# A change to a kernel

A Trainium2 kernel in raw Bass. Each change is traced through the code before it is run; then its result is given, and at the end why.

## The inputs

The reference program's inputs, by name, type and shape:

~~~text
x: float32 [4, 512, 512]
fside_BxS2xS2_0: float32 [4, 512, 512]
ctx_1024: float32 [4, 512, 256]
L0_attn_w_qa: float32 [512, 384]
L0_attn_q_norm_w: float32 [384]
L0_attn_w_qb: float32 [384, 3072]
L0_attn_w_kva: float32 [512, 192]
L0_attn_kv_norm_w: float32 [128]
L0_attn_w_kvb: float32 [128, 4096]
L0_attn_w_o: float32 [2048, 512]
L0_ffn_router_w: float32 [8, 512]
L0_ffn_w1: float32 [8, 512, 128]
L0_ffn_w2: float32 [8, 128, 512]
L0_ffn_w3: float32 [8, 512, 128]
~~~

## The kernel

This version passes the check below. Parts that the changes do not touch are left out, as marked.

~~~python
import concourse.bass as bass
from concourse import mybir
from contextlib import ExitStack
import math
B, L, D = 4, 512, 512
P = 128
TB = L // P
NT = B * TB
DC = D // P
H, DN, DR, DV = 16, 128, 64, 128
QL, KVL = 384, 128
QC = QL // P
AW = QL + KVL + DR
NPAIR = B * H // 2
# ... lines 15 to 20 left out
def decoder_layer(nc, x, fside, ctxw, w_qa, q_norm_w, w_qb, w_kva, kv_norm_w, w_kvb, w_o,
# ... lines 22 to 24 left out
    RMAX = bass.bass_isa.ReduceOp.max
    es = ExitStack()
    def sem(name):
        return es.enter_context(nc.semaphore(name))
    def at(t, off, n):
        return t[:, off:off + n] if isinstance(off, int) else t[:, bass.ds(off, n)]
    x1_dram = nc.dram_tensor("x_after_attention", (B, L, D), fp32, kind="Internal").ap()
    with es:
        ident16 = es.enter_context(nc.sbuf_tensor("ident16", [P, P], fp16))
# ... lines 34 to 40 stand in the diff
        amax = scal[:, 8:13]
        amx = scal[:, 13:18]
        ainv = scal[:, 18:23]
        uk = scal[:, 23:24]
        sc_exp = scal[:, 24:25]
        sc_y = scal[:, 25:26]
        sc_kr = scal[:, 26:27]
        ua2 = scal[:, 27:29]
# ... lines 49 to 54 stand in the diff
        place = [0]
        def take(cols, dt=fp32):
            words = cols if dt in (fp32, u32) else (cols + 1) // 2
            a = arena[:, place[0]:place[0] + words]
            place[0] += words
# ... lines 60 to 62 left out
        WQ = take(2 * QC * H * DN, fp16)
        WR = take(2 * QC * H * DR, fp16)
        early_free = place[0]
        WO = take(2 * H * D, fp16)
# ... lines 67 to 69 left out
        CT_N, CN_N, KR_N = 2 * (QC + 1) * L, 2 * TB * KVL, 3 * L
# ... lines 71 to 76 left out
        XA = take(TB * D)
# ... lines 78 to 83 left out
        XT = take(D)
# ... lines 85 to 104 left out
        SO = arena[:, early_free:early_free + H * D]
        place[0] = fixed
        SB = take(QC * H * (DN + DR))
        SK = take(H * (DN + DV))
        HB = take(2 * 2 * QC * DN, fp16)
# ... lines 110 to 113 left out
        HO = take(2 * 2 * D, fp16)
        HBT = take(2 * 2 * QC * P, fp16)
        HKT = take(2 * 2 * 2 * P, fp16)
        assert place[0] <= prepared
        const_made = sem("const_made")
        tab_in = sem("tab_in")
        wa_in, wb_in, wk_in, wo_in, nw_in = (sem(n) for n in ("wa_in", "wb_in", "wk_in", "wo_in", "nw_in"))
        normed = sem("normed")
# ... lines 122 to 127 stand in the diff
        hw_qh, hw_ql, hw_oh, hw_ol = sem("hw_qh"), sem("hw_ql"), sem("hw_oh"), sem("hw_ol")
        dve_set = sem("dve_set")
        xt_in, ln_stat, ln_agg, ln_var, ln_rstd, xn_made, xn_hi, xn_lo = (
            sem(n) for n in ("xt_in", "ln_stat", "ln_agg", "ln_var", "ln_rstd", "xn_made", "xn_hi", "xn_lo"))
        xn_t, xn_te, qa_mm, kv_mm, sq_done, sv_made, srq_made = (
            sem(n) for n in ("xn_t", "xn_te", "qa_mm", "kv_mm", "sq_done", "sv_made", "srq_made"))
        cf_made, ch_hi, ch_lo, kr_own, kr_made, cn_made, ct_t, kr_t, ct_te, kr_te = (
            sem(n) for n in ("cf_made", "ch_hi", "ch_lo", "kr_own", "kr_made", "cn_made", "ct_t", "kr_t", "ct_te", "kr_te"))
        srq_pow = sem("srq_pow")
        s_mm, s_max, s_bias, s_exp, s_rc, s_hi, s_lo, pt_t, pt_te = (
            sem(n) for n in ("s_mm", "s_max", "s_bias", "s_exp", "s_rc", "s_hi", "s_lo", "pt_t", "pt_te"))
        s_r4 = sem("s_r4")
        pv_mm, o_hi, o_lo, qn_mm, qn_hi, qn_lo = (sem(n) for n in ("pv_mm", "o_hi", "o_lo", "qn_mm", "qn_hi", "qn_lo"))
        r_mm, r_rot, r_sum, r_hi, r_split, r_th, r_tl, r_teh, r_tel = (
            sem(n) for n in ("r_mm", "r_rot", "r_sum", "r_hi", "r_split", "r_th", "r_tl", "r_teh", "r_tel"))
        y_mm, y_added, xa_in, xa_out = sem("y_mm"), sem("y_added"), sem("xa_in"), sem("xa_out")
        TRI = ((0, 0), (0, 1), (1, 0))
        S_BANKS, T_BANK, O_BANK, Y_BANK, Q_BANK, R_BANK, P_BANK = (0, 1), 2, 3, 4, 5, 6, 7
# ... lines 146 to 151 left out
        def rows_of(par, first, n, rows, tile):
            v = at(arena16, place_of(par) + first, n).rearrange("p (a q) -> p a q", a=rows)
            return v[:, :, tile * P:(tile + 1) * P] if isinstance(tile, int) else v[:, :, bass.ds(tile * P, P)]
        def part_ct(par, tile):
            return rows_of(par, 0, CT_N, 2 * (QC + 1), tile)
# ... lines 157 to 160 left out
        def ct(par, hl, chunk, tok, n):
            return at(arena16, place_of(par) + ((hl * 4 + chunk) * L + tok), n)
        def cn(par, hl, tile):
            return at(arena16, place_of(par) + (CT_N + (hl * TB + tile) * P), P)
        def kr(par, kind, tok, n):
            return at(arena16, place_of(par) + (CT_N + CN_N + kind * L + tok), n)
        def wq(hl, chunk, head):
            return at(WQ, (hl * QC + chunk) * H * DN + head * DN, DN)
        def wr(hl, chunk, pair):
            return at(WR, (hl * QC + chunk) * H * DR + pair * 2 * DR, 2 * DR)
        def wo(hl, head):
            return at(WO, head * (2 * D) + hl * D, D)
        def ot(gpar, hl, head, tok, n):
            return at(OT, gpar * (2 * GH * L) + head * L + (hl * GH) * L + tok, n)
        def qn(h, hl, tok, n):
            return QN[:, (h * 2 + hl) * L + tok:(h * 2 + hl) * L + tok + n]
        def qr(par, kind, tok, n):
            return QR[:, (par * 3 + kind) * L + tok:(par * 3 + kind) * L + tok + n]
        def pt(hp, hl, kt, q, n):
            o = ((hp * 2 + hl) * TB + kt) * L + q
            return PT[:, o:o + n]
        def walk(eng, pair):
# ... lines 183 to 188 left out
            with eng.Fori(3, 12) as d:
# ... lines 190 to 192 left out
            with eng.Fori(12, 15) as d:
# ... lines 194 to 202 left out
        XALL_AT = XA_AT - (B - 1) * TB * D
        XALL = arena[:, XALL_AT:XALL_AT + NT * D]
        place[0] = 0
        WF = [take(TB * D) for _ in range(2)]
        WC = [take(TB * INNER) for _ in range(2)]
# ... lines 208 to 212 left out
        NX = [take(TB * D) for _ in range(2)]
        HF = [take(TB * D) for _ in range(2)]
        WSB = [take(D) for _ in range(1)]
        assert place[0] <= XALL_AT
        place[0] = XALL_AT + NT * D
        ones = take(P)
        SG = [take(TB * INNER) for _ in range(2)]
        AG = [take(TB * INNER) for _ in range(2)]
# ... lines 221 to 226 left out
        RT = take(DC * E)
        sm = [take(100) for _ in range(2)]
        AMT = [t[:, 0:32] for t in sm]
        AM = [t[:, 32:40] for t in sm]
        SS, RS = [t[:, 40:44] for t in sm], [t[:, 44:48] for t in sm]
        XM, WM = [t[:, 48:52] for t in sm], [t[:, 52:56] for t in sm]
        IV = [t[:, 56:60] for t in sm]
        q6, qmv, qcar = sm[0][:, 60:84], sm[1][:, 60:68], sm[1][:, 68:69]
        qeps, qrs = sm[1][:, 70:74], sm[1][:, 74:78]
        place[0] = moe
        MXT = take(D)
        XT32, XTB = take(D), take(D, bf16)
        MSG = take(E * FF)
        MH = take(E * FF, bf16)
        MHT = take(E * FF, bf16)
        ms = take(100)
# ... lines 243 to 246 left out
        (wf_in, wc_in, w1_in, w3_in, w2_in, rw_in, w_cast) = (
            sem(n) for n in ("wf_in", "wc_in", "w1_in", "w3_in", "w2_in", "rw_in", "w_cast"))
        x_in = [sem(f"x_in{b}") for b in range(B - 1)]
        late_const = sem("late_const")
        q_stat, q_agg, q_var, q_rstd, q_norm = (sem(n) for n in ("q_stat", "q_agg", "q_var", "q_rstd", "q_norm"))
        c_t, c_max, c_own, c_pow, c_diag, c_bc = (sem(n) for n in ("c_t", "c_max", "c_own", "c_pow", "c_diag", "c_bc"))
        x_q, x_t, x_te, w_q, w_t, w_te = (sem(n) for n in ("x_q", "x_t", "x_te", "w_q", "w_t", "w_te"))
        qx_r, qw_r, v_diag, v_bc, v_own, l_mm, l_out = (
            sem(n) for n in ("qx_r", "qw_r", "v_diag", "v_bc", "v_own", "l_mm", "l_out"))
        w_row, s_row, w_scaled, qx_c, qw_c, x_own, w_own = (
            sem(n) for n in ("w_row", "s_row", "w_scaled", "qx_c", "qw_c", "x_own", "w_own"))
        act_s, act_m, wsb_made, x2_made = sem("act_s"), sem("act_m"), sem("wsb_made"), sem("x2_made")
        rt_t, rt_made = sem("rt_t"), sem("rt_made")
        m_stat, m_agg, m_var, m_rstd, m_norm, m_t, m_t32, m_tb = (
            sem(n) for n in ("m_stat", "m_agg", "m_var", "m_rstd", "m_norm", "m_t", "m_t32", "m_tb"))
        m_sc, m_own, m_dz, m_ez, m_w = (sem(n) for n in ("m_sc", "m_own", "m_dz", "m_ez", "m_w"))
        m_x, m_silu, m_h, m_ht, m_hte, m_y, m_out, y_out = (
            sem(n) for n in ("m_x", "m_silu", "m_h", "m_ht", "m_hte", "m_y", "m_out", "y_out"))
        LIN = ((D, 0), (INNER, 1))
        def batch_of(r, u):
            return (r * 2 + (u + B - 1)) & (B - 1)
        def layer_of(r, l, u):
            return r * 4 + (l * 2 + u)
        def xall(n):
            return at(XALL, n * D, D)
        def later_sync(sp):
# ... lines 273 to 280 left out
            for l in range(2):
                for u in range(2):
                    load_weights(u, l, batch_of(0, u))
# ... lines 284 to 287 left out
            for b in range(B - 1):
                sp.dma_start(at(XALL, b * TB * D, TB * D).rearrange("p (t n) -> p t n", t=TB),
# ... lines 290 to 296 left out
            for l in range(2):
                for u in range(2):
                    load_weights(u, l, batch_of(1, u), layer_of(0, l, u))
            with sp.Fori(0, NT) as n:
                sp.wait_ge(m_out, n + 1)
                sp.dma_start(out.rearrange("b l n -> (b l) n")[bass.ds(n * P, P), :], xall(n)).then_inc(y_out, 16)
            sp.wait_ge(y_out, 16 * NT)
        def later_pool(pool):
            pool.wait_ge(y_added, NPAIR)
            pool.memset(ones, 1.0).then_inc(late_const, 1)
            with pool.Fori(0, B // 2) as r:
                for u in range(2):
                    pool.wait_ge(q_var, r * 2 + u + 1)
                    pool.tensor_tensor(qrs, qeps, half, ALU.pow).then_inc(q_rstd, 1)
                for wid, l in LIN:
                    nc_ = wid // P
                    for u in range(2):
                        pool.wait_ge(c_max, layer_of(r, l, u) + 1)
                        pool.tensor_tensor(SS[u][:, 0:nc_], AM[u][:, 0:nc_], phalf[:, 0:nc_], ALU.pow).then_inc(c_pow, 1)
                    for u in range(2):
                        li = layer_of(r, l, u)
                        W = WF[u] if l == 0 else WC[u]
                        pool.wait_ge(s_row, li + 1)
                        for t in range(TB):
# ... lines 321 to 326 stand in the diff
                                pool.wait_ge(act_s, (r * 2 + u) * TB + t + 1)
                                pool.tensor_tensor(AG[u][:, t * INNER:(t + 1) * INNER],
                                                   SG[u][:, t * INNER:(t + 1) * INNER],
                                                   HF[u][:, t * D + INNER:(t + 1) * D], ALU.mult).then_inc(act_m, 1)
            pool.wait_ge(l_out, B * 2 * TB)
# ... lines 332 to 342 stand in the diff
            act.wait_ge(w1_in, DC * 16)
            act.activation(W1B, W1S, ACT.Copy).then_inc(w_cast, 1)
            act.wait_ge(w3_in, DC * 16)
            act.activation(W3B, W3S, ACT.Copy).then_inc(w_cast, 1)
            def quantised(r, l, u, kind):
                wid, li = LIN[l][0], layer_of(r, l, u)
# ... lines 349 to 351 left out
                rows = (NX[u] if l == 0 else AG[u]) if kind == 0 else HF[u]
                for t in range(TB):
                    act.wait_ge(made, li * TB + t + 1)
                    act.activation(QX[u][:, t * D:t * D + wid], rows[:, t * stride:t * stride + wid], ACT.Copy,
# ... lines 356 to 361 left out
            def silu(r, u):
                for t in range(TB):
                    act.wait_ge(l_out, layer_of(r, 0, u) * TB + t + 1)
                    act.activation(SG[u][:, t * INNER:(t + 1) * INNER], HF[u][:, t * D:t * D + INNER], ACT.Silu)\
                        .then_inc(act_s, 1)
            with act.Fori(0, B // 2) as r:
                for l in range(2):
                    for u in range(2):
                        wid, li = LIN[l][0], layer_of(r, l, u)
# ... lines 371 to 375 left out
                    for u in range(2):
                        act.wait_ge(w_row, layer_of(r, l, u) + 1)
# ... lines 378 to 398 left out
            with act.Fori(1, NT - 1) as n:
# ... lines 400 to 402 left out
            silus(NT - 1)
            evac(NT - 2)
            evac(NT - 1)
        def later_dve(dve):
# ... lines 407 to 414 left out
            def norm_batch(r, u):
                s = r * 2 + u
                X = at(XALL, batch_of(r, u) * TB * D, TB * D)
                for t in range(TB):
                    last = dve.bn_stats(q6[:, 6 * t:6 * t + 6], xall(batch_of(r, u) * TB + t))
# ... lines 420 to 426 left out
                dve.tensor_scalar(qeps, qmv.rearrange("p (t a) -> p t a", a=2)[:, :, 1], 1e-5, None, ALU.add)\
                    .then_inc(q_var, 1)
                dve.wait_ge(q_rstd, s + 1)
                for t in range(TB):
                    dve.tensor_scalar(NX[u][:, t * D:(t + 1) * D], xall(batch_of(r, u) * TB + t),
                                      qmv[:, 2 * t:2 * t + 1], qrs[:, t:t + 1], ALU.subtract, ALU.mult)\
                        .then_inc(q_norm, 1)
            def scales(r, l, u):
                wid, li = LIN[l][0], layer_of(r, l, u)
# ... lines 436 to 438 left out
                for t in range(2 * TB):
                    a = (TB + t if t < TB else t - TB) * 4
                    dve.wait_ge(c_t, li * 2 * TB + t + 1)
                    dve.tensor_reduce(AMT[u][:, a:a + c], banks[4 * u + t % 2][:, 0:wid].rearrange("p (c q) -> p c q", c=c),
                                      AX.X, ALU.max, apply_absolute_value=True).then_inc(c_bc, 1)
                dve.wait_ge(c_bc, li * 2 * TB + 2 * TB)
                for k in range(2):
                    last = dve.tensor_reduce(am[:, 4 * k:4 * k + c],
                                             AMT[u][:, 16 * k:16 * k + 16].rearrange("p (t c) -> p c t", c=4)[:, 0:c],
                                             AX.X, ALU.max)
# ... lines 449 to 460 left out
            def quantise(r, l, u, kind):
                wid, li = LIN[l][0], layer_of(r, l, u)
                vlink = chain(*((x_own, w_own)[kind], li, (4, 3)[kind]))
                src = (NX[u] if l == 0 else AG[u]) if kind == 0 else (WF[u] if l == 0 else WC[u])
                dst, sc, made = ((src, XM[u], x_q), (HF[u], WM[u], w_q))[kind]
                m3 = src.rearrange("p (t n) -> p t n", t=TB)
# ... lines 467 to 475 left out
                vlink(dve.tensor_reduce(sc, d3[:, :, 0:wid], AX.X, ALU.max, apply_absolute_value=True))
                vlink(dve.tensor_scalar(sc, sc, 1e-6, 1.0 / QMAX, ALU.max, ALU.mult))
                vlink(dve.reciprocal(iv, sc))
                for t in range(TB):
                    dve.tensor_scalar(d3[:, t, 0:wid], d3[:, t, 0:wid], iv[:, t:t + 1], ROUND,
                                      ALU.mult, ALU.add).then_inc(made, 1)
# ... lines 482 to 486 left out
            def clip(r, l, u, kind):
                wid, li = LIN[l][0], layer_of(r, l, u)
# ... lines 489 to 492 left out
            def outputs(r, l, u):
                li = layer_of(r, l, u)
                dve.wait_ge(wsb_made, li + 1)
                dve.wait_ge(qw_r, li * TB + TB)
                for t in range(TB):
                    dve.wait_ge(l_mm, li * TB + t + 1)
# ... lines 499 to 505 stand in the diff
            dve.wait_ge(late_const, 1)
            with dve.Fori(0, B // 2) as r:
                for u in range(2):
                    if u == 1:
                        for b in range(B - 1):
                            dve.wait_ge(x_in[b], 16)
                    norm_batch(r, u)
                for l in range(2):
# ... lines 514 to 517 left out
                    clip(r, l, 0, 0)
                    quantise(r, l, 0, 1)
                    clip(r, l, 1, 0)
                    quantise(r, l, 1, 1)
                    clip(r, l, 0, 1)
                    clip(r, l, 1, 1)
# ... lines 524 to 540 stand in the diff
                link(dve.tensor_copy(SCO, banks[1][:, 0:E]))
                dve.memset(mcar2, 0.0)
                link(dve.max(MX, SCO))
                dve.tensor_tensor(DZ, MX[:, 1:2], MX[:, 0:1], ALU.subtract).then_inc(m_dz, 1)
                link(dve.max_index(IX, MX, SCO))
                link(dve.tensor_copy(IXF, IX))
                dve.wait_ge(m_ez, n + 1)
                link(dve.tensor_scalar(DEN, EZ, 1.0, None, ALU.add))
                link(dve.reciprocal(P1, DEN))
                link(dve.tensor_tensor(P2, P1, EZ, ALU.mult))
                dve.tensor_scalar(WV, IOTA, IXF[:, 0:1], P1, ALU.is_equal, ALU.mult)
                dve.tensor_scalar(WV2, IOTA, IXF[:, 1:2], P2, ALU.is_equal, ALU.mult).then_inc(m_w, 1)
                dve.wait_ge(m_w, 2 * n + 1)
                dve.tensor_tensor(WV, WV, WV2, ALU.add).then_inc(m_w, 1)
            def gate(n):
                dve.wait_ge(m_silu, n + 1)
                dve.wait_ge(m_w, 2 * n + 2)
                if not (isinstance(n, int) and n == 0):
                    dve.wait_ge(m_ht, n)
                for e in range(E):
                    o = (e % 4) * FF
                    last = dve.scalar_tensor_tensor(out=MH[:, e * FF:(e + 1) * FF],
                                                    in0=banks[4 + e // 4][:, o:o + FF], scalar=WV[:, e:e + 1],
                                                    in1=MSG[:, e * FF:(e + 1) * FF], op0=ALU.mult, op1=ALU.mult)
                last.then_inc(m_h, 1)
            def add_out(n):
                dve.wait_ge(m_y, n + 1)
                dve.tensor_tensor(xall(n), banks[7][:, :], xall(n), ALU.add).then_inc(m_out, 1)
            dve.wait_ge(late_const, 2)
            dve.wait_ge(rt_t, 1)
            dve.tensor_copy(RT, banks[7][:, 0:DC * E]).then_inc(rt_made, 1)
            norm(0)
# ... lines 573 to 584 stand in the diff
        def later_pe(pe):
            def channels(r, l, u):
                wid, li = LIN[l][0], layer_of(r, l, u)
                W, src = (WF[u], NX[u]) if l == 0 else (WC[u], AG[u])
                pe.wait_ge(wf_in if l == 0 else wc_in, 32 * r + 32)
                if l == 1:
                    pe.wait_ge(l_out, (li - 1) * TB)
                for t in range(2 * TB):
# ... lines 593 to 596 left out
                    for q in range(wid // P):
                        a = (W if t < TB else src)[:, (t % TB) * wid + q * P:(t % TB) * wid + (q + 1) * P]
                        last = pe.transpose(banks[4 * u + t % 2][:, q * P:(q + 1) * P], a, identf[:, :])
                    last.then_inc(c_t, 1)
            def spread(r, l, u):
                wid, li = LIN[l][0], layer_of(r, l, u)
# ... lines 603 to 606 left out
            def quantised_t(r, l, u, kind):
                wid, li = LIN[l][0], layer_of(r, l, u)
# ... lines 609 to 620 left out
            def layer(r, l, u):
                c, li = LIN[l][0] // P, layer_of(r, l, u)
# ... lines 623 to 625 left out
                for t in range(TB):
                    if t >= 2:
                        pe.wait_ge(l_out, li * TB + t - 1)
# ... lines 629 to 633 left out
            with pe.Fori(0, B // 2) as r:
# ... lines 635 to 645 left out
            pe.wait_ge(x2_made, B)
# ... lines 647 to 651 left out
            def front(n):
                pe.wait_ge(m_norm, n + 1)
                if not (isinstance(n, int) and n == 0):
                    pe.wait_ge(m_t32, n)
                for q in range(DC):
                    last = pe.transpose(banks[0][:, q * P:(q + 1) * P], MXT[:, q * P:(q + 1) * P], identf[:, :])
                last.then_inc(m_t, 1)
            def router(n):
                pe.wait_ge(m_t32, n + 1)
                for q in range(DC):
                    last = pe.matmul(banks[1][:, 0:E], XT32[:, q * P:(q + 1) * P], RT[:, q * E:(q + 1) * E],
                                     start=(q == 0), stop=(q == DC - 1))
                last.then_inc(m_sc, 1)
            def up(n):
                pe.wait_ge(m_tb, n + 1)
                if not (isinstance(n, int) and n == 0):
                    pe.wait_ge(m_h, n)
# ... lines 669 to 693 left out
            with pe.Fori(1, NT - 1) as n:
# ... lines 695 to 699 left out
            up(NT - 1)
            hidden_t(NT - 2)
            down(NT - 2)
            hidden_t(NT - 1)
            down(NT - 1)
        block = es.enter_context(nc.Block())
        @block.sync
        def _(sp):
            def load_xa(b):
                src = x[b] if isinstance(b, int) else x[bass.ds(b, 1)].rearrange("a l n -> (a l) n")
                sp.dma_start(XA.rearrange("p (t n) -> p t n", t=TB),
                             src.rearrange("(t p) n -> p t n", p=P)).then_inc(xa_in, 16)
# ... lines 712 to 720 left out
            sp.dma_start(SB.rearrange("p (c n) -> p c n", c=QC),
                         w_qb.rearrange("(c p) n -> p c n", p=P)).then_inc(wb_in, 16)
            sp.dma_start(SO.rearrange("p (h n) -> p h n", h=H),
                         w_o.rearrange("(h p) n -> p h n", p=P)).then_inc(wo_in, 16)
            def load_xt(n):
# ... lines 726 to 728 left out
                src = xf[n * P:(n + 1) * P, :] if isinstance(n, int) else xf[bass.ds(n * P, P), :]
                sp.dma_start(XT, src).then_inc(xt_in, 16)
            def store_xa(b):
                sp.wait_ge(y_added, 8 * b + 8)
                dst = x1_dram[b] if isinstance(b, int) else x1_dram[bass.ds(b, 1)].rearrange("a l n -> (a l) n")
# ... lines 734 to 738 left out
            with sp.Fori(1, 3) as b:
# ... lines 740 to 749 left out
        def _(pool):
            pool.memset(half, -0.5).then_inc(const_made, 1)
# ... lines 752 to 763 left out
            def prep_rstd(n):
                pool.wait_ge(ln_var, n + 1)
                pool.tensor_tensor(rstd, veps, half[:, 0:1], ALU.pow).then_inc(ln_rstd, 1)
            def prep_norm(n):
                pool.wait_ge(sv_made, n + 1)
                pool.tensor_tensor(srq, sv, half[:, 0:2], ALU.pow).then_inc(srq_pow, 1)
# ... lines 770 to 773 left out
            def rope_sum(i):
                pool.wait_ge(r_rot, i + 1)
                pool.tensor_tensor(RT1, RT1, RT2, ALU.add).then_inc(r_sum, 1)
            def rope_split(i):
                pool.wait_ge(r_hi, i + 1)
                v = RH.rearrange("p (a k d) -> p a k d", k=2, d=DR)
                pool.tensor_tensor(RL.rearrange("p (a d) -> p a d", d=DR),
                                   RT1.rearrange("p (a d) -> p a d", d=DR), v[:, :, 0, :], ALU.subtract)\
# ... lines 782 to 796 left out
            pool.wait_ge(amax_done, 1)
            pool.partition_all_reduce(amx[:, 0:3], amax[:, 0:3], P, RMAX).then_inc(amax_all, 1)
            for n in range(TB):
                if n + 1 < TB:
                    prep_rstd(n + 1)
# ... lines 802 to 807 stand in the diff
            later_pool(pool)
        @block.scalar
        def _(act):
            act.preload_act_table_set("exp_and_others")
            def split_head(h, hp):
                if not (isinstance(h, int) and h < 2):
                    act.wait_ge(hw_t, 2 * h - 2)
                B3 = SB.rearrange("p (c h n) -> p c h n", c=QC, h=H)
                src = B3[:, :, h:h + 1, :] if isinstance(h, int) else B3[:, :, bass.ds(h, 1), :]
                src = src.rearrange("p c a n -> p c (a n)")
                act.activation(HB[:, hp * 768:hp * 768 + 384].rearrange("p (c n) -> p c n", c=QC),
                               src[:, :, 0:DN], ACT.Copy, scale=ainv[:, 3:4])
                R3 = WR[:, 0:QC * H * DR].rearrange("p (c n) -> p c n", c=QC)
                dst = R3[:, :, h * DR:(h + 1) * DR] if isinstance(h, int) else R3[:, :, bass.ds(h * DR, DR)]
                act.activation(dst, src[:, :, DN:DN + DR], ACT.Copy, scale=ainv[:, 3:4])
                for kv in range(2):
                    last = act.activation(HK[:, hp * 512 + kv * 256:hp * 512 + kv * 256 + P],
                                          at(SK, h * 256 + kv * P, P), ACT.Copy, scale=ainv[:, 1 + kv:2 + kv])
                last.then_inc(hw_hi, 1)
            def split_out(h, hp):
                if not (isinstance(h, int) and h < 2):
                    act.wait_ge(hw_o, h - 1)
                act.activation(HO[:, hp * 1024:hp * 1024 + D], at(SO, h * D, D), ACT.Copy,
                               scale=ainv[:, 4:5]).then_inc(ho_hi, 1)
# ... lines 832 to 834 left out
            def head_products(h, hp):
                act.wait_ge(hw_q, h + 1)
                q3 = WQ[:, 0:QC * H * DN].rearrange("p (c n) -> p c n", c=QC)
                act.activation(q3[:, :, bass.ds(h * DN, DN)], banks[2 + 4 * hp][:, 0:384].rearrange("p (c n) -> p c n", c=QC),
# ... lines 839 to 841 left out
            def all_heads():
                act.wait_ge(units, 2)
                split_head(0, 0)
                split_head(1, 1)
                split_out(0, 0)
                split_out(1, 1)
                transposed(0, 0)
                with act.Fori(0, H // 2 - 1) as hh:
                    for hp in range(2):
                        transposed(hh * 2 + (hp + 1), 1 - hp)
                        split_head(hh * 2 + (hp + 2), hp)
                        head_products(hh * 2 + hp, hp)
                        split_out(hh * 2 + (hp + 2), hp)
                with act.Fori(H // 2 - 1, H // 2) as hh:
                    transposed(hh * 2 + 1, 1)
                    head_products(hh * 2, 0)
                    head_products(hh * 2 + 1, 1)
# ... lines 859 to 892 left out
            def pt_evac(i, g):
# ... lines 894 to 899 left out
                src = bank16[T_BANK].rearrange("p (l k q) -> p l k q", l=2, k=TB)
                act.activation(dst[:, :, 0:k + 1, k * P:(k + 1) * P], src[:, :, 0:k + 1, :],
# ... lines 902 to 948 left out
            act.wait_ge(units, 1)
            act.activation(WA[:, 0:DC * AW], SA, ACT.Copy, scale=ainv[:, 0:1]).then_inc(wa_hi, 1)
            prep_te(0, T_BANK)
            for n in range(TB):
# ... lines 953 to 959 left out
                if n < QC:
                    act.wait_ge(wb_in, 16)
                    act.wait_ge(nw_in, 32)
                    w = SB[:, n * 3072:(n + 1) * 3072]
# ... lines 964 to 974 left out
        def _(dve):
# ... lines 976 to 980 left out
            def units_of_latents():
                dve.wait_ge(amax_all, 1)
                own(dve.tensor_scalar(amx[:, 0:3], amx[:, 0:3], 1e-30, None, ALU.max))
                own(dve.reciprocal(ainv[:, 0:3], amx[:, 0:3]))
                own(dve.tensor_tensor(uk, amx[:, 0:1], amx[:, 1:2], ALU.max))
                own(dve.reciprocal(ainv[:, 1:2], uk))
                own(dve.tensor_scalar(sc_kr, ainv[:, 1:2], amx[:, 0:1], None, ALU.mult))
                own(dve.tensor_scalar(ua2[:, 0:1], amx[:, 0:1], amx[:, 0:1], 1.0 / QL, ALU.mult, ALU.mult))
                dve.tensor_scalar(ua2[:, 1:2], amx[:, 0:1], amx[:, 0:1], 1.0 / KVL, ALU.mult, ALU.mult)\
                    .then_inc(units, 1)
                dve.wait_ge(units, 1)
                dve.wait_ge(wa_hi, 1)
                dve.scalar_tensor_tensor(out=WA[:, DC * AW:2 * DC * AW], in0=SA, scalar=ainv[:, 0:1],
                                         in1=WA[:, 0:DC * AW], op0=ALU.mult, op1=ALU.subtract).then_inc(wa_lo, 1)
            def units_of_heads():
                dve.wait_ge(amax_all, 2)
                own(dve.tensor_scalar(amx[:, 3:5], amx[:, 3:5], 1e-30, None, ALU.max))
                own(dve.reciprocal(ainv[:, 3:5], amx[:, 3:5]))
                own(dve.tensor_scalar(sc_exp, uk, amx[:, 3:4], 1.0 / math.sqrt(DN + DR), ALU.mult, ALU.mult))
                dve.tensor_scalar(sc_y, amx[:, 2:3], amx[:, 4:5], 1.0 / PSCALE, ALU.mult, ALU.mult).then_inc(units, 1)
            def split_head(h, hp):
                dve.wait_ge(hw_hi, h + 1)
                B3 = SB.rearrange("p (c h n) -> p c h n", c=QC, h=H)
                src = B3[:, :, h:h + 1, :] if isinstance(h, int) else B3[:, :, bass.ds(h, 1), :]
                src = src.rearrange("p c a n -> p c (a n)")
# ... lines 1006 to 1027 stand in the diff
            def head_products(h, hp):
                dve.wait_ge(hw_qh, h + 1)
                q3 = WQ[:, 0:QC * H * DN].rearrange("p (c n) -> p c n", c=QC)
                q3l = WQ[:, QC * H * DN:].rearrange("p (c n) -> p c n", c=QC)
                dve.tensor_tensor(q3l[:, :, bass.ds(h * DN, DN)], banks[2 + 4 * hp][:, 0:384].rearrange("p (c n) -> p c n", c=QC),
                                  q3[:, :, bass.ds(h * DN, DN)], ALU.subtract).then_inc(hw_ql, 1)
                dve.wait_ge(hw_oh, h + 1)
                dve.tensor_tensor(wo(1, h), banks[3 + 4 * hp][:, :], wo(0, h), ALU.subtract).then_inc(hw_ol, 1)
            def all_heads():
# ... lines 1037 to 1051 stand in the diff
                    head_products(hh * 2 + 1, 1)
            def prep_ln(n):
                if isinstance(n, int) and n < TB:
                    dve.wait_ge(xa_in, 16)
                    src = XA[:, n * D:(n + 1) * D]
                else:
                    dve.wait_ge(xt_in, 16 * (n - TB) + 16)
                    src = XT
                dve.bn_stats(st6, src).then_inc(ln_stat, 1)
# ... lines 1061 to 1064 left out
                dve.tensor_scalar(veps, mv[:, 1:2], 1e-5, None, ALU.add).then_inc(ln_var, 1)
            def prep_xn(n):
                dve.wait_ge(ln_rstd, n + 1)
                src = XA[:, n * D:(n + 1) * D] if isinstance(n, int) and n < TB else XT
                dve.tensor_scalar(XN, src, mv[:, 0:1], rstd, ALU.subtract, ALU.mult).then_inc(xn_made, 1)
            def prep_lo(n):
                dve.wait_ge(xn_hi, n + 1)
                dve.tensor_tensor(XH[:, D:2 * D], XN, XH[:, 0:D], ALU.subtract).then_inc(xn_lo, 1)
            def prep_var(n):
                dve.wait_ge(sq_done, n + 1)
                dve.tensor_scalar(sv[:, 0:1], ssq[:, 0:1], ua2[:, 0:1], 1e-6, ALU.mult, ALU.add)
                dve.tensor_scalar(sv[:, 1:2], ssq[:, 1:2], ua2[:, 1:2], 1e-6, ALU.mult, ALU.add).then_inc(sv_made, 1)
# ... lines 1077 to 1079 left out
            def prep_rope(n, tile):
                ps = banks[Y_BANK]
                dve.wait_ge(sq_done, n + 1)
                cos = at(ROPE, tile * 2 * DR, DR)
                sin0 = at(ROPE, (TB + tile) * 2 * DR, DR // 2)
                sin1 = at(ROPE, (TB + tile) * 2 * DR + DR // 2, DR // 2)
# ... lines 1086 to 1090 left out
            def prep_rope_sum(n):
                dve.wait_ge(kr_own, 4 * n + 1)
                dve.tensor_tensor(KF[:, 0:DR], KF[:, 0:DR], KF[:, DR:2 * DR], ALU.add).then_inc(kr_own, 1)
# ... lines 1094 to 1100 left out
                dve.tensor_tensor(KN[:, DR:P], KF[:, DR:2 * DR], KN[:, 0:DR], ALU.subtract).then_inc(kr_made, 1)
            def prep_split(n):
# ... lines 1103 to 1108 left out
                dve.tensor_tensor(CH[:, 512:1024], CF, CH[:, 0:512], ALU.subtract).then_inc(ch_lo, 1)
# ... lines 1110 to 1116 left out
            def row_max(G, g):
                n = ((g & 3) + 1) * P
                dve.wait_ge(s_mm, G + 1)
                dve.tensor_reduce(NEGM[:, g % 2:g % 2 + 1], banks[S_BANKS[g % 2]][:, 0:n], AX.X, ALU.max,
                                  negate=True).then_inc(s_max, 1)
            def normalise(G, g):
# ... lines 1123 to 1134 left out
                dve.scalar_tensor_tensor(out=lo, in0=p, scalar=R4[:, k:k + 1], in1=hi, op0=ALU.mult,
                                         op1=ALU.subtract).then_inc(s_lo, 1)
            def out_lo(Hd, gpar, slot):
                dve.wait_ge(o_hi, Hd + 1)
                dve.tensor_tensor(ot(gpar, 1, slot, 0, L), banks[O_BANK][:, :], ot(gpar, 0, slot, 0, L),
                                  ALU.subtract).then_inc(o_lo, 1)
            def qn_lo_(Hd, h):
                dve.wait_ge(qn_hi, Hd + 1)
                dve.tensor_tensor(qn(h, 1, 0, L), banks[Q_BANK][:, :], qn(h, 0, 0, L), ALU.subtract).then_inc(qn_lo, 1)
# ... lines 1144 to 1161 left out
            def add_y(q):
                dve.wait_ge(y_mm, q + 1)
                dve.wait_ge(xa_in, 16 * (q >> 3) + 16)
                xa = at(XA, (q & 3) * D, D)
                dve.scalar_tensor_tensor(out=xa, in0=banks[Y_BANK][:, :], scalar=sc_y, in1=xa, op0=ALU.mult,
                                         op1=ALU.add).then_inc(y_added, 1)
# ... lines 1168 to 1210 left out
            def largest(dst, src):
                return dve.tensor_reduce(dst, src, AX.X, ALU.max, apply_absolute_value=True)
# ... lines 1213 to 1220 left out
            k3 = SK.rearrange("p (h n) -> p h n", h=H)
            dve.tensor_reduce(amax[:, 1:2], k3[:, :, 0:DN], AX.XY, ALU.max, apply_absolute_value=True)
            dve.tensor_reduce(amax[:, 2:3], k3[:, :, DN:DN + DV], AX.XY, ALU.max, apply_absolute_value=True)\
# ... lines 1224 to 1226 left out
            for n in range(TB):
# ... lines 1228 to 1237 left out
                if n >= 1:
                    dve.wait_ge(normed, n)
                    last = largest(amaxq[:, n - 1:n], SB[:, (n - 1) * 3072:n * 3072])
# ... lines 1241 to 1243 left out
            largest(amax[:, 4:5], SO).then_inc(amax_done, 1)
# ... lines 1245 to 1257 left out
        def _(pe):
# ... lines 1259 to 1272 left out
            def multiply_head(h, hp):
# ... lines 1274 to 1284 left out
                pe.wait_ge(ho_lo, h + 1)
# ... lines 1286 to 1289 left out
            def all_heads():
# ... lines 1291 to 1294 left out
                with pe.Fori(1, H // 2 - 1) as hh:
                    for hp in range(2):
                        transpose_head(hh * 2 + (hp + 1), 1 - hp)
                        multiply_head(hh * 2 + hp, hp)
                with pe.Fori(H // 2 - 1, H // 2) as hh:
                    transpose_head(hh * 2 + 1, 1)
                    multiply_head(hh * 2, 0)
                    multiply_head(hh * 2 + 1, 1)
# ... lines 1303 to 1330 left out
            def rope_mm(i, prep=None):
# ... lines 1332 to 1337 left out
                for t in range(TB):
                    k = 0
                    for c in range(QC):
                        for a, b in TRI:
                            last = pe.matmul(banks[R_BANK][:, t * P:(t + 1) * P], ct(bp, a, c, t * P, P),
                                             wr(b, c, i & 7), start=(k == 0), stop=(k == 3 * QC - 1))
# ... lines 1344 to 1362 left out
            def nope_mm(i, h):
# ... lines 1364 to 1369 left out
                for c in range(QC):
                    for a, b in TRI:
                        last = pe.matmul(banks[Q_BANK][:, :], wq(a, c, (i & 7) * 2 + h), ct(bp, b, c, 0, L),
                                         start=(k == 0), stop=(k == 3 * QC - 1))
                        k += 1
                last.then_inc(qn_mm, 1)
            def scores(i, j, g):
# ... lines 1377 to 1387 left out
                pe.matmul(bank[:, 0:n], qn(h, 0, q, P), ct(bp, 0, QC, 0, n), start=True, stop=False)
                pe.matmul(bank[:, 0:n], qn(h, 0, q, P), ct(bp, 1, QC, 0, n), start=False, stop=False)
                pe.matmul(bank[:, 0:n], qn(h, 1, q, P), ct(bp, 0, QC, 0, n), start=False, stop=False)
# ... lines 1391 to 1393 left out
            def probs_t(i, g):
# ... lines 1395 to 1398 left out
                for hl in range(2):
                    for kt in range(k + 1):
                        o = (g % 2) * 1024 + hl * L + kt * P
                        last = pe.transpose(bank16[T_BANK][:, (hl * 4 + kt) * P:(hl * 4 + kt + 1) * P], PH[:, o:o + P],
# ... lines 1403 to 1472 left out
                    pe.wait_ge(kr_te, n)
                prep_t2(n, None, O_BANK)
                if n + 1 < TB:
                    prep_mm(n + 1)
            all_heads()
# ... lines 1478 to 1483 stand in the diff
            nope_mm(0, 0)
            walk(pe, pair)
            for g in (6, 7):
                probs_t(NPAIR - 1, g)
            values(NPAIR - 1, 1)
# ... lines 1489 to 1523 left out
~~~

## The check

Each version is built for the chip and then run in the instruction-level simulator with its race detector on. The run must end, and the outputs must be finite and agree with the reference within bounds. A version can fail by a data race, a semaphore race, a deadlock, NaN or inf, wrong values, a read of memory that it has not written, or a refusal by the build. The simulator fills memory that was never written with NaN and refuses most reads of bytes that still belong to an earlier tile.

## Change 1, to the kernel above

~~~diff
--- before.py
+++ after.py
@@ -34,7 +34,7 @@
         identb = es.enter_context(nc.sbuf_tensor("identb", [P, P], bf16))
         identf = es.enter_context(nc.sbuf_tensor("identf", [P, P], fp32))
         maskb = es.enter_context(nc.sbuf_tensor("maskb", [P, P], bf16))
-        scal = es.enter_context(nc.sbuf_tensor("scal", [P, 40], fp32))
+        scal = es.enter_context(nc.sbuf_tensor("scal", [P, 44], fp32))
         banks = [es.enter_context(nc.psum_tensor(f"bank{i}", [P, 512], fp32)) for i in range(8)]
         half = scal[:, 0:4]
         phalf = scal[:, 4:8]
@@ -49,6 +49,7 @@
         eone = scal[:, 29:30]
         zerof = scal[:, 30:31]
         qnw, knw = scal[:, 34:37], scal[:, 37:38]
+        heads_carry = scal[:, 38:42]
         amaxq = scal[:, 31:34]
         ARENA = 52200
         arena = es.enter_context(nc.sbuf_tensor("arena", [P, ARENA], fp32))
@@ -122,6 +123,8 @@
         amax_done, amax_all, units = sem("amax_done"), sem("amax_all"), sem("units")
         wa_hi, wa_lo = sem("wa_hi"), sem("wa_lo")
         hw_hi, hw_lo = sem("hw_hi"), sem("hw_lo")
+        wr_scaled, ho_scaled = sem("wr_scaled"), sem("ho_scaled")
+        wr_lo = sem("wr_lo")
         ho_hi, ho_lo = sem("ho_hi"), sem("ho_lo")
         hw_t, hw_teb, hw_tek = sem("hw_t"), sem("hw_teb"), sem("hw_tek")
         hw_q, hw_o = sem("hw_q"), sem("hw_o")
@@ -321,6 +324,10 @@
                             last = pool.tensor_tensor(HF[u][:, t * D:t * D + wid], W[:, t * wid:(t + 1) * wid],
                                                       WSB[u][:, 0:wid], ALU.mult)
                         last.then_inc(w_scaled, 1)
+                    if l == 1:
+                        pool.wait_ge(l_out, layer_of(r, 1, 0) * TB + TB)
+                        X = at(XALL, batch_of(r, 0) * TB * D, TB * D)
+                        pool.tensor_tensor(X, X, HF[0], ALU.add).then_inc(x2_made, 1)
                     if l == 0:
                         for u in range(2):
                             for t in range(TB):
@@ -332,11 +339,21 @@
             for e in range(E):
                 last = pool.memset(IOTA[:, e:e + 1], float(e))
             last.then_inc(late_const, 1)
-            with pool.Fori(0, NT) as n:
+            def rstd_of(n):
                 pool.wait_ge(m_var, n + 1)
                 pool.tensor_tensor(mrs, meps, half[:, 0:1], ALU.pow).then_inc(m_rstd, 1)
+            def second(n):
                 pool.wait_ge(m_dz, n + 1)
                 pool.tensor_tensor(EZ, eone, DZ, ALU.pow).then_inc(m_ez, 1)
+            rstd_of(0)
+            second(0)
+            rstd_of(1)
+            rstd_of(2)
+            second(1)
+            with pool.Fori(1, NT - 2) as n:
+                rstd_of(n + 2)
+                second(n + 1)
+            second(NT - 1)
         def later_act(act):
             act.preload_act_table_set("silu_and_others")
             act.wait_ge(y_added, NPAIR)
@@ -499,7 +516,7 @@
                     dve.scalar_tensor_tensor(out=HF[u][:, t * D:(t + 1) * D], in0=banks[4 * u + t % 2][:, :],
                                              scalar=XM[u][:, t:t + 1], in1=WSB[u], op0=ALU.mult,
                                              op1=ALU.mult).then_inc(l_out, 1)
-                if l == 1:
+                if l == 1 and u == 1:
                     dve.wait_ge(l_out, li * TB + TB)
                     X = at(XALL, batch_of(r, u) * TB * D, TB * D)
                     dve.tensor_tensor(X, X, HF[u], ALU.add).then_inc(x2_made, 1)
@@ -524,17 +541,21 @@
                     for u in range(2):
                         outputs(r, l, u)
             dve.wait_ge(x2_made, B)
-            def norm(n):
+            def stats(n):
                 dve.bn_stats(m6, xall(n)).then_inc(m_stat, 1)
                 dve.wait_ge(m_stat, n + 1)
                 dve.memset(mcar, 0.0)
                 dve.bn_aggr(mmv, m6).then_inc(m_agg, 1)
                 dve.wait_ge(m_agg, n + 1)
                 dve.tensor_scalar(meps, mmv[:, 1:2], 1e-5, None, ALU.add).then_inc(m_var, 1)
+            def apply(n):
                 dve.wait_ge(m_rstd, n + 1)
                 if not (isinstance(n, int) and n == 0):
                     dve.wait_ge(m_t, n)
                 dve.tensor_scalar(MXT, xall(n), mmv[:, 0:1], mrs, ALU.subtract, ALU.mult).then_inc(m_norm, 1)
+            def norm(n):
+                stats(n)
+                apply(n)
             def route(n):
                 link = chain(m_own, n, 7)
                 dve.wait_ge(m_sc, n + 1)
@@ -573,12 +594,17 @@
             route(0)
             norm(1)
             gate(0)
+            norm(2)
             route(1)
-            with dve.Fori(1, NT - 1) as n:
-                norm(n + 1)
+            with dve.Fori(1, NT - 2) as n:
                 gate(n)
+                stats(n + 2)
                 add_out(n - 1)
+                apply(n + 2)
                 route(n + 1)
+            gate(NT - 2)
+            add_out(NT - 3)
+            route(NT - 1)
             gate(NT - 1)
             add_out(NT - 2)
             add_out(NT - 1)
@@ -802,6 +828,30 @@
                 prep_norm(n)
             pool.wait_ge(amax_done, 2)
             pool.partition_all_reduce(amx[:, 3:5], amax[:, 3:5], P, RMAX).then_inc(amax_all, 1)
+            def split_rest(h, hp):
+                pool.wait_ge(hw_hi, h + 1)
+                pool.tensor_tensor(heads_carry[:, 2 * hp:2 * hp + 1], half[:, 0:1], half[:, 0:1], ALU.mult)
+                B3 = SB.rearrange("p (c h n) -> p c h n", c=QC, h=H)
+                src = B3[:, :, h:h + 1, :] if isinstance(h, int) else B3[:, :, bass.ds(h, 1), :]
+                src = src.rearrange("p c a n -> p c (a n)")
+                def r3(hl):
+                    w = WR[:, hl * QC * H * DR:(hl + 1) * QC * H * DR].rearrange("p (c n) -> p c n", c=QC)
+                    return w[:, :, h * DR:(h + 1) * DR] if isinstance(h, int) else w[:, :, bass.ds(h * DR, DR)]
+                rot = src[:, :, DN:DN + DR]
+                pool.tensor_scalar(rot, rot, ainv[:, 3:4], None, ALU.mult).then_inc(wr_scaled, 1)
+                pool.wait_ge(wr_scaled, h + 1)
+                pool.tensor_tensor(r3(1), rot, r3(0), ALU.subtract).then_inc(wr_lo, 1)
+                pool.wait_ge(ho_hi, h + 1)
+                pool.tensor_tensor(heads_carry[:, 2 * hp + 1:2 * hp + 2], half[:, 0:1], half[:, 0:1], ALU.mult)
+                o = hp * 1024
+                rows = at(SO, h * D, D)
+                pool.tensor_scalar(rows, rows, ainv[:, 4:5], None, ALU.mult).then_inc(ho_scaled, 1)
+                pool.wait_ge(ho_scaled, h + 1)
+                pool.tensor_tensor(HO[:, o + D:o + 2 * D], rows, HO[:, o:o + D], ALU.subtract).then_inc(ho_lo, 1)
+            pool.wait_ge(units, 2)
+            with pool.Fori(0, H // 2) as hh:
+                for hp in range(2):
+                    split_rest(hh * 2 + hp, hp)
             rope_sum(0)
             rope_split(0)
             walk(pool, pair)
@@ -1006,22 +1056,12 @@
                 b2 = HB[:, hp * 768:(hp + 1) * 768].rearrange("p (l c n) -> p l c n", l=2, c=QC)
                 dve.scalar_tensor_tensor(out=b2[:, 1], in0=src[:, :, 0:DN], scalar=ainv[:, 3:4],
                                          in1=b2[:, 0], op0=ALU.mult, op1=ALU.subtract)
-                def r3(hl):
-                    w = WR[:, hl * QC * H * DR:(hl + 1) * QC * H * DR].rearrange("p (c n) -> p c n", c=QC)
-                    return w[:, :, h * DR:(h + 1) * DR] if isinstance(h, int) else w[:, :, bass.ds(h * DR, DR)]
-                dve.scalar_tensor_tensor(out=r3(1), in0=src[:, :, DN:DN + DR], scalar=ainv[:, 3:4],
-                                         in1=r3(0), op0=ALU.mult, op1=ALU.subtract)
                 for kv in range(2):
                     o = hp * 512 + kv * 256
                     last = dve.scalar_tensor_tensor(out=HK[:, o + P:o + 2 * P], in0=at(SK, h * 256 + kv * P, P),
                                              scalar=ainv[:, 1 + kv:2 + kv], in1=HK[:, o:o + P],
                                                     op0=ALU.mult, op1=ALU.subtract)
                 last.then_inc(hw_lo, 1)
-            def split_out(h, hp):
-                dve.wait_ge(ho_hi, h + 1)
-                o = hp * 1024
-                dve.scalar_tensor_tensor(out=HO[:, o + D:o + 2 * D], in0=at(SO, h * D, D), scalar=ainv[:, 4:5],
-                                         in1=HO[:, o:o + D], op0=ALU.mult, op1=ALU.subtract).then_inc(ho_lo, 1)
             def transposed(h, hp):
                 dve.wait_ge(hw_t, 2 * h + 1)
                 dve.tensor_copy(HBT[:, hp * 768:(hp + 1) * 768], bank16[4 * hp][:, 0:768]).then_inc(hw_teb, 1)
@@ -1037,15 +1077,12 @@
                 units_of_heads()
                 split_head(0, 0)
                 split_head(1, 1)
-                split_out(0, 0)
-                split_out(1, 1)
                 transposed(0, 0)
                 with dve.Fori(0, H // 2 - 1) as hh:
                     for hp in range(2):
                         transposed(hh * 2 + (hp + 1), 1 - hp)
                         split_head(hh * 2 + (hp + 2), hp)
                         head_products(hh * 2 + hp, hp)
-                        split_out(hh * 2 + (hp + 2), hp)
                 with dve.Fori(H // 2 - 1, H // 2) as hh:
                     transposed(hh * 2 + 1, 1)
                     head_products(hh * 2, 0)
@@ -1478,6 +1515,7 @@
             pe.wait_ge(hw_ql, H)
             pe.wait_ge(hw_ol, H)
             pe.wait_ge(kr_te, TB)
+            pe.wait_ge(wr_lo, H)
             rope_mm(0)
             rope_t_hi(0)
             rope_t_lo(0)
~~~

### Trace

1. The diff, hunk by hunk.
 - `scal` goes from 40 to 44 columns, and `heads_carry` takes columns 38:42.
 - New semaphores are `wr_scaled`, `ho_scaled` and `wr_lo`.
 - Pool `later_pool`: the residual add for u=0 (XALL, HF[0], `x2_made`).
 - Pool: the one loop becomes `rstd_of` and `second`, with a new order (`meps`, `mrs`, `DZ`, `EZ`).
 - DVE `outputs`: the residual add is now for u=1 only.
 - DVE: `norm` splits into `stats` and `apply`, and the order of `norm`, `gate`, `route` and `add_out` changes.
 - Pool: `split_rest` (SB, SO, WR, HO), incrementing `wr_lo` and `ho_lo`.
 - DVE: the rotary half of `split_head` and all of `split_out` go.
 - PE: `wait_ge(wr_lo, H)` before `rope_mm(0)`.

2. `heads_carry`. Column 37 is `knw` and 38:42 was unused, so columns 42 and 43 are spare. Its operand `half` is set by the first Pool memset. The value read is -0.5 and nothing printed reads the result. No alias.

3. `split_rest` on SB. For h=0 Pool waits `hw_hi >= 1`, which ACT increments after it has read columns DN:DN+DR and written WR's high half. Pool then scales `rot` in place. DVE's `split_head` still reads `src[:, :, 0:DN]`, which is disjoint columns. Would Pool read its own result too early? `pool.wait_ge(wr_scaled, h + 1)` stands between. The operands are all SBUF, which Pool may touch. `r3(1)` has no other writer left, and PE gets it through `pe.wait_ge(wr_lo, H)` = 16, with sixteen increments from 8 × 2 trips.

4. `split_rest` on SO. `largest(amax[:, 4:5], SO)` must come before the in-place scaling: Pool waits `units >= 2`, which follows `amax_all` 2 and so `amax_done` 2. ACT's read of SO is closed by `ho_hi >= h+1`. SO and WO share bytes: head h of WO is D words, the same words as SO row h. WO head h is written after `hw_o`-side products, and PE's `multiply_head` has `pe.wait_ge(ho_lo, h + 1)`, which Pool increments after its last read of row h. For the reuse of HO at h=2, ACT waits `hw_o >= 1` before `ho_hi` 3, and Pool's write follows `ho_hi` 3. Closed.

5. Could Pool stall a cycle there? `split_rest(h)` waits only on `units`, ACT's `hw_hi`, `ho_hi` and its own semaphores. ACT's head 2 needs `hw_t` and `hw_o` from heads already supplied. `rope_sum(0)` comes after all 16 heads, and the PE product it needs waits for `wr_lo` 16 as well. No cycle in the printed lines.

6. The residual add on Pool. At r=0, `layer_of(0,1,0)` = 2, so the wait is `l_out >= 12`: layers 0, 1 and 2, four tiles each, the exact point at which HF[0] holds layer 2. At r=1 it is 28. Does DVE rewrite HF[0] in `quantise(1, 0, 0, 1)` before Pool has read it? `norm_batch` on DVE first waits `q_rstd >= s+1`, s=2, and Pool issues that power after the add on a strict FIFO. Each core serves its own partitions in turn, and completion is joined over all eight, so the later increment covers the earlier read. `x2_made` reaches 4 only with all four adds, two from each engine, and the printed waits ask for B = 4.

7. Router stage, trip counts. DVE `apply` runs 0, 1, 2, then n+2 = 3..15. `route` runs 0, 1, then 2..14, then 15. `gate` runs 0, 1..13, 14, 15. `add_out` runs 0..12, 13, 14, 15. Pool `rstd_of` runs 0, 1, 2, 3..15, and `second` runs 0, 1, 2..14, 15. The orders agree: in trip n both engines do rstd n+2 and then second n+1. `mrs` is rewritten only after `m_var` n+3, which DVE issues behind `apply(n+1)`. MXT is closed by `dve.wait_ge(m_t, n)`.

8. What did the old order protect besides data flow? `router(n)` on PE writes `banks[1][:, 0:E]`, and its only wait is `pe.wait_ge(m_t32, n + 1)`. `route(n)` on DVE reads the bank: `link(dve.tensor_copy(SCO, banks[1][:, 0:E]))`. No printed wait on PE asks for `m_own`, `m_dz` or `m_w`. Question: what keeps `router(k+1)` from overwriting bank 1 before `route(k)` copied it?

 Before the change the chain was this: `router(k+1)` needs `m_t32` k+2, that needs `front(k+1)`, that waits `m_norm >= k+2`, and `norm(k+1)` stood on DVE after `route(k)`. So the copy came first.

9. The same chain after the change, first trip. DVE now runs `norm(2)` and then `route(1)`. `m_norm` = 3 is reached before the copy of token 1's scores. PE: `front(2)` waits `m_norm >= 3` and `m_t32 >= 2`, both possible without `route(1)`. `router(2)` then waits `m_t32 >= 3` and writes bank 1. DVE's `route(1)` waits `m_sc >= 2`, satisfied by `router(1)`, and reads bank 1. Nothing in this chain puts the read before the write.

 Middle trip, n=6: `apply(8)` gives `m_norm` 9, and then `route(7)` reads bank 1. `router(8)` needs only `m_norm` 9 and `m_t32` 9. The same gap. Last trip, n=13: `apply(15)`, then `route(14)`, against `router(15)`.

10. Can another wait on PE close it? `up(n)` waits `m_h >= n`, that is `gate(n-1)`. Work that would prove `route(1)` finished is `gate(1)`, i.e. `m_h` 2. The printed tail is `up(15)`, `hidden_t(14)`, `down(14)`, `hidden_t(15)`, `down(15)`, which makes the loop's trip n hold `up(n)`, `hidden_t(n-1)` and `down(n-1)`. With the scores of n+1 made in that trip, `router(2)` has behind it `up(1)`, at most `hidden_t(0)` and `down(0)`: `gate(0)` only, and DVE runs `gate(0)` before `norm(2)`. The loop's five lines, the ACT maker of `m_t32` and part of `up` are left out, so a wait there cannot be excluded, but none is in the diff.

 Pool gives no help: `rstd_of(n + 2)` stands before `second(n + 1)`, so `m_rstd` proves nothing about `route(n+1)`.

11. Consequence. PE writing and DVE reading one bank in the same quadrants with no order is the collision the Trainium skill's PSUM page describes, where the hardware does not arbitrate. On a typical schedule the copy probably comes first, since `front(2)`, its evacuation and `router(2)` take longer, so values may come out right; the order is still not enforced.

12. Weighing. The split of head weights, the Pool residual add and the counts close. The open place is bank 1 between `route(k)` and `router(k+1)`, on every k from 1 to 14, because `apply(k+1)` moved ahead of `route(k)`. The forecast is a data race reported on bank 1; the remaining doubt is the omitted PE and ACT lines.

Verdict before the run: it fails with a data race (chance of passing: 22 in 100).

### Result

The version failed with a data race.

~~~text
PsumBankConflict: PSUM bank conflict (core 0): PE WRITE(bank1) and the earlier DVE READ(bank1) both use PSUM bank 1, partitions 0-31, and nothing orders them: the earlier instruction is DVE instruction #2556 and engine PE is only synchronized with DVE instructions through #2555.
Prior Instruction I-5523 : DVE TensorCopy wait:S[m_sc]>=2 out=[dt.float32@arena_set+23824:[[52200, 128], [1, 8]]] in=[dt.float32@bank1_set:[[512, 128], [1, 8]]]  update:S[m_own]++1
Current Instruction I-12987 :  PE Matmult wait:S[m_t32]>=R[PE_tmp_12966] out=[dt.float32@bank1_set:[[512, 128], [1, 8]]] in=[dt.float32@arena_set+50816:[[52200, 128], [1, 8]], dt.float32@arena_set+20992:[[52200, 128], [1, 128]]] start_tensor_calc=True stop_tensor_calc=False tile_size=(128, 128) tile_position=(0, 0) 
Prior Instruction Traceback:
  File 
~~~

## Trying a fix

Steps 8 and 9 found this fault: the PE Matmult waiting only on `m_t32` is `router(2)`, and the DVE TensorCopy with `m_sc` >= 2 is `route(1)`, #2556. PE is synchronized only through #2555. The traceback is cut. `router` must wait for the previous copy.

~~~diff
--- before.py
+++ after.py
@@ -684,4 +684,6 @@
                 last.then_inc(m_t, 1)
             def router(n):
+                if not (isinstance(n, int) and n == 0):
+                    pe.wait_ge(m_dz, n)
                 pe.wait_ge(m_t32, n + 1)
                 for q in range(DC):
~~~

`m_dz` reaches n in `route(n - 1)`, behind its copy on DVE, so `router(n)` can no longer overtake that read. `route(n - 1)` needs `router(n - 1)`, `up(n - 2)` and `down(n - 3)`, likely all earlier on PE, so a cycle is unlikely. `m_dz` rises once per token. The left-out loop order and a later hidden fault remain the doubts. Chance of passing: 88 in 100.

The patched version passed the check.

The pass confirms that `pe.wait_ge(m_dz, n)` orders bank 1 and closes no cycle in the simulator; the patched version was not run on a chip. It cures the fault and keeps the change's DVE order. `m_dz` rises behind the copy, the max and the subtraction, so `router` waits slightly past the copy; a wait for the copy's own count on `m_own` may also serve, but `chain` is left out. The forecast's PE order was a guess at left-out lines.

## Why change 1 failed

The deciding rule is the PSUM page's in the Trainium skill: a TensorE write and a VectorE read of one bank and quadrant must be ordered by a semaphore wait, direct or through a chain of waits. Before the change no printed wait on PE named the copy; DVE's program order, with `route(k)` ahead of `norm(k + 1)`, and the waits from `m_norm` to `m_t32` protected it. A chip is exposed too: an overlap raises `PSUM_COLLISION` and can spoil the read. Whether the two would overlap there was not run.

The trace in hindsight. Steps 8 and 9 decided it: the old chain through `m_norm`, then its loss on the first trip. The range in step 12, "every k from 1 to 14", recounts correctly: `apply(15)` precedes `route(14)`.

Step 10 rested on left-out lines, the PE loop body and part of `up`; the message settles that doubt, since it shows that no wait there ordered the copy before the write. The guess in step 11, "the copy probably comes first", agrees with the message, which names the DVE read as the earlier of the two; the order on a chip was not run. The trace named no second fault, and the patched version showed none in the check.

To carry over. When a software pipeline is reordered so that a producer's input is made one step earlier, check each buffer that the step leads to overwriting, in PSUM by bank and quadrant, for an access whose only protection was its old place ahead of that step. Look for a wait, direct or through a chain, that proves this access complete before the overwrite.
